# A change to a kernel

A Trainium2 kernel in raw Bass. Each change is traced through the code before it is run; then its result is given, and at the end why.

## The inputs

From the reference program:

~~~python
kernel_name = 'mk_conv_preact_d1_conv_nhwc384_r2_fe2ccc'
_drawn_inputs = setup_inputs
def setup_inputs(seed: int=0):
    np.random.seed(seed)
    _w = jnp.asarray
    def _rec_inputs():
        import jax
        import jax.numpy as jnp
        _gk = jax.random.key(seed)
        x = -0.0001204 + 0.9999 * jax.random.normal(jax.random.fold_in(_gk, 1), (8, 56, 88, 192), jnp.float32)
        return x
    x = _rec_inputs()
    def _L0_conv_setup():
        import jax, jax.numpy as jnp
        import numpy as np
        WH, WW = (7, 11)
        NUM_HEADS = 8
        key = jax.random.key(seed)
        ks = jax.random.split(key, 5)
        B, H, W, C = (8, 56, 88, 192)
        x = jax.random.normal(ks[0], (B, H, W, C), dtype=jnp.float32)
        s = 1.0 / np.sqrt(C)
        qkv_w = jax.random.normal(ks[1], (C, 3 * C), dtype=jnp.float32) * s
        qkv_b = jax.random.normal(ks[2], (3 * C,), dtype=jnp.float32) * 0.02
        proj_w = jax.random.normal(ks[3], (C, C), dtype=jnp.float32) * s
        proj_b = jax.random.normal(ks[4], (C,), dtype=jnp.float32) * 0.02
        return {'x': x, 'qkv_w': qkv_w, 'qkv_b': qkv_b, 'proj_w': proj_w, 'proj_b': proj_b}
    _L0_conv_all = _L0_conv_setup()
    _L0_conv_in = {k: v for k, v in _L0_conv_all.items() if k in ('qkv_w', 'qkv_b', 'proj_w', 'proj_b')}
    del _L0_conv_all
    return {'x': x, 'L0_conv_qkv_w': _L0_conv_in['qkv_w'], 'L0_conv_qkv_b': _L0_conv_in['qkv_b'], 'L0_conv_proj_w': _L0_conv_in['proj_w'], 'L0_conv_proj_b': _L0_conv_in['proj_b']}
def setup_inputs(seed=0):
    import zlib
    import numpy as np
    out = dict(_drawn_inputs(seed))
    spreads = {}
    factors = {'L0_conv_qkv_b': 2.72, 'L0_conv_proj_b': 2.989}
    for name, (base, spread) in spreads.items():
        noise = np.random.default_rng([zlib.crc32(name.encode()), seed]).standard_normal(out[name].shape)
        drawn = base * np.exp(spread * noise) if base else spread * noise
        out[name] = jnp.asarray(drawn.astype(out[name].dtype))
    for name, factor in factors.items():
        out[name] = (out[name] * factor).astype(out[name].dtype)
    return out
~~~

## The kernel

This version passes the check below. Parts that the changes do not touch are left out, as marked.

~~~python
import math
from contextlib import ExitStack
import concourse.bass as bass
from concourse import mybir
F32 = mybir.dt.float32
F32R = mybir.dt.float32r
F16 = mybir.dt.float16
ALU = mybir.AluOpType
ACT = mybir.ActivationFunctionType
AXIS = mybir.AxisListType
RMAX = bass.bass_isa.ReduceOp.max
BATCH, HEIGHT, WIDTH, CH = 8, 56, 88, 192
WIN_H, WIN_W = 7, 11
TOK = WIN_H * WIN_W
TOKE = TOK + 1
HEADS, HD = 8, 24
GROUPS, GCH = 32, 6
EPS = 1e-5
NWC = WIDTH // WIN_W
STRIPS = 2
ROWS = STRIPS * WIN_H
PART = ROWS * NWC
BLOCKS = BATCH * HEIGHT // ROWS
BLOCKS_IMG = HEIGHT // ROWS
WINS = STRIPS * NWC
PAIRS = WINS // 2
N_PAIRS = BLOCKS * PAIRS
TILES = WIN_W
COLS = WINS * TOK
CA, CB = 128, CH - 128
ROW_G, NG, NJ = 32, 4, 2
AUG = HD + 1
STEP_TILES = [(0, 2), (2, 2), (4, 2), (6, 1), (7, 1), (8, 1), (9, 1), (10, 1)]
BODY = 2
SLOTS = BODY * PAIRS
LAST_IT = BLOCKS // BODY - 1
PREP_LEAD = PAIRS + 2
X_LEAD = PAIRS + 1
O_LAG = 2
P_LAG = PAIRS + O_LAG
Y_LAG = PAIRS - 2
V_BUFS = 4
FULL = 128
PAD = FULL - TOK
AUG_ONE = 32768.0
MARGIN = 4.0
LOG_SHIFT = math.log(64.0)
A_HI, B_BOTH, A_LO = range(3)
def window_attention(nc, x, qkv_w, qkv_b, proj_w, proj_b, out):
    x_blk = x.rearrange("b (s r) (w c) d -> (b s) (r w) (c d)", r=ROWS, c=WIN_W)
    out_blk = out.rearrange("b (s r) (w c) d -> (b s) (r w) (c d)", r=ROWS, c=WIN_W)
    with ExitStack() as ctx:
        def sb(name, shape, dt=F32):
            return ctx.enter_context(nc.sbuf_tensor(name, shape, dt))
        def sem(name):
            return ctx.enter_context(nc.semaphore(name))
        ident = sb("ident", [128, 128])
        ident16 = sb("ident16", [128, 128], F16)
# ... lines 59 to 62 left out
        PARTS = ("hiA", "loA", "hiB", "loB")
        wqk = {k: sb(f"wqk_{k}", [128, 4, NG, ROW_G], F16) for k in PARTS}
        wv = {k: sb(f"wv_{k}", [128, CH], F16) for k in PARTS}
        wp = {k: sb(f"wp_{k}", [128, CH], F16) for k in PARTS}
# ... lines 67 to 69 left out
        bias_out = sb("bias_out", [PART, CH])
        big_parts, big_own, big = sb("big_parts", [128, 4, 3]), sb("big_own", [128, 4]), sb("big", [128, 4])
        big_inv = sb("big_inv", [128, 4])
        exp_scale, out_scale, exp_shift = sb("exp_scale", [128, 1]), sb("out_scale", [128, 1]), sb("exp_shift", [128, 1])
        HALF = 2 * WIN_W
        x_stat = [sb(f"x_stat{h}", [PART, HALF, CH]) for h in range(2)]
        stat6 = sb("stat6", [PART, 2, GROUPS, 6])
        mean_all, var_all = sb("mean_all", [PART, BATCH * GROUPS]), sb("var_all", [PART, BATCH * GROUPS])
        rstd_all, newton = sb("rstd_all", [PART, BATCH * GROUPS]), sb("newton", [PART, BATCH * GROUPS])
        st_dev, st_sq = sb("st_dev", [PART, 2, GROUPS, 2]), sb("st_sq", [PART, 2, GROUPS, 2])
        st_sum = sb("st_sum", [PART, GROUPS])
        x_norm = [sb(f"x_norm{p}", [PART, TILES, CH]) for p in range(2)]
        x_split = [sb(f"x_split{p}", [PART, TILES, 2 * CH], F16) for p in range(2)]
        y_blk = [sb(f"y_blk{p}", [PART, TILES, CH]) for p in range(2)]
        xT = [sb(f"xT{p}", [128, 3, COLS + PAD], F16) for p in range(2)]
        oT = [sb(f"oT{p}", [128, 3, TILES, PART], F16) for p in range(2)]
        def sb_qk(name):
            return sb(name, [128, 4 * TOKE + PAD], F16)
# ... lines 88 to 93 left out
        probs = sb("probs", [TOK, NG * 4 * TOK])
        p_hi = [sb(f"p_hi{p}", [TOK, NG * 4 * TOK + PAD], F16) for p in range(2)]
        p_lo = sb("p_lo", [TOK, NG * 4 * TOK + PAD], F16)
        recip = sb("recip", [TOK, 2 * HEADS, 1])
        o_sb = sb("o_sb", [TOK, 2, CH])
        o_split = sb("o_split", [TOK, 2, 2 * CH], F16)
        ps_s = ctx.enter_context(nc.psum_tensor("ps_s", [128, NG, 512], F32))
        ps_q = ctx.enter_context(nc.psum_tensor("ps_q", [128, 512], F32))
        ps_k = ctx.enter_context(nc.psum_tensor("ps_k", [128, 512], F32))
        ps_a = ctx.enter_context(nc.psum_tensor("ps_a", [128, 512], F32))
        ps_b = ctx.enter_context(nc.psum_tensor("ps_b", [128, 512], F32))
        ps_b16 = ps_b[:, :].bitcast(F16)
        pe_scores, pe_scoresT, pe_max = sem("pe_scores"), sem("pe_scoresT"), sem("pe_max_added")
        pe_q, pe_k, pe_v = sem("pe_q"), sem("pe_k"), sem("pe_v")
        pe_av, pe_oT, pe_proj, pe_xT = sem("pe_av"), sem("pe_oT"), sem("pe_proj"), sem("pe_xT")
        act_q, act_k, act_v, act_exp = sem("act_q"), sem("act_k"), sem("act_v"), sem("act_exp")
        act_o, act_xT = sem("act_o"), sem("act_xT")
        dve_max, dve_q, dve_k, dve_v = sem("dve_max"), sem("dve_q"), sem("dve_k"), sem("dve_v")
        dve_norm, dve_recip = sem("dve_norm"), sem("dve_recip")
        dve_oT, dve_out = sem("dve_oT"), sem("dve_out")
        pool_p, pool_o, pool_x, pool_y = sem("pool_p"), sem("pool_o"), sem("pool_x"), sem("pool_y")
# ... lines 115 to 117 left out
        pool_x_steps, pool_passed = sem("pool_x_steps"), sem("pool_passed")
# ... lines 119 to 125 left out
        def reach(eng, semaphore, count):
            if isinstance(count, int) and count <= 0:
                return
            eng.wait_ge(semaphore, count)
        def exists(index, limit=N_PAIRS):
            return not isinstance(index, int) or 0 <= index < limit
        def parity(s):
            return (s // PAIRS) % 2
        def slots(eng, slot):
            for s in range(-PREP_LEAD, SLOTS):
                slot(0, s)
            with eng.Fori(1, LAST_IT) as it:
                base = eng.snap(it * SLOTS)
                for s in range(SLOTS):
                    slot(base, s)
            for s in range(SLOTS + P_LAG + 1):
                slot(LAST_IT * SLOTS, s)
        def xT_tokens(buf, chunk, c):
            v = xT[buf][:, chunk, 0:COLS].rearrange("p (t w c r) -> p t w c r", t=STRIPS, w=NWC, c=WIN_W)
            return v[:, :, :, c, :]
        def xT_psum(chunk, c):
            at = (3 * c + chunk) * PART
            return ps_b16[:, at:at + PART].rearrange("p (t r w) -> p t w r", t=STRIPS, r=WIN_H)
        def oT_tokens(buf, chunk, pair):
            strip, w = 2 * pair // NWC, 2 * pair % NWC
            v = oT[buf][:, chunk, :, :].rearrange("p c (t r w) -> p t w c r", t=STRIPS, r=WIN_H)
            return v[:, strip, w:w + 2, :, :]
        def oT_psum(chunk):
            at = 2 * chunk * TOKE
            return ps_b16[:, at:at + 2 * TOKE].rearrange("p (w n) -> p w n", w=2)[:, :, 0:TOK]\
                .rearrange("p w (c r) -> p w c r", c=WIN_W)
        def scores(row0=0):
            return ps_s[row0:row0 + TOK, :, 0:4 * TOKE].rearrange("p g (a n) -> p g a n", a=4)[:, :, :, 0:TOK]
        def by_window(t, j):
            return t[:, 2 * j * TOKE:2 * (j + 1) * TOKE].rearrange("p (w n) -> p w n", w=2)[:, :, 0:TOK]
        block = ctx.enter_context(nc.Block())
        @block.sync
        def _(sp):
            sp.dma_start(wA[:, :], qkv_w[0:CA, :]).then_inc(dma_w, 16)
            sp.dma_start(wB[0:CB, :], qkv_w[CA:CH, :]).then_inc(dma_w, 16)
            sp.dma_start(wB[CB:128, :], qkv_w[CA:CH, :]).then_inc(dma_w, 16)
# ... lines 167 to 180 left out
            def load_half(b, h, reads):
                reach(sp, stat_read, reads)
                src = x_blk[bass.ds(b * BLOCKS_IMG + 2 * h, 2), :, :].rearrange("s p f -> p s f")
                sp.dma_start(x_stat[h][:, :, :].rearrange("p (s c) d -> p s (c d)", s=2), src)\
                    .then_inc(dma_stat[h], 16)
# ... lines 186 to 191 left out
            def load_x(c, par, count):
                reach(sp, pool_x, count)
                sp.dma_start(x_norm[par][:, :, :].rearrange("p c d -> p (c d)"), x_blk[c, :, :])\
                    .then_inc(dma_x[par], 16)
            def store_y(c, par, rows_done):
                reach(sp, dve_out, rows_done)
                sp.dma_start(out_blk[c, :, :], y_blk[par][:, :, :].rearrange("p c d -> p (c d)"))\
                    .then_inc(dma_out[par], 16)
            def load_y(c, par, stored):
                reach(sp, dma_out[par], stored)
                sp.dma_start(y_blk[par][:, :, :].rearrange("p c d -> p (c d)"), x_blk[c, :, :])\
                    .then_inc(dma_y[par], 16)
            def step(base, blk, c):
                now = base + blk * PAIRS
                par = blk % 2
                if exists(now + 2 * PAIRS):
                    load_x(c + 2, par, now + PAIRS)
                if exists(now - 2 * PAIRS):
                    store_y(c - 2, par, now - PAIRS)
                if exists(now):
                    load_y(c, par, base + (blk // 2) * 16)
# ... lines 213 to 224 left out
        def _(pool):
            nc.gpsimd.memset(ident[:, :], 0.0).then_inc(pool_const, 1)
            nc.gpsimd.memset(b_qk[:, :], 0.0).then_inc(pool_const, 1)
            nc.gpsimd.memset(zeros[:, :], 0.0).then_inc(pool_const, 1)
            nc.gpsimd.memset(aug[:, 0:2], 0.0).then_inc(pool_const, 1)
            nc.gpsimd.memset(aug[:, 2:4], AUG_ONE).then_inc(pool_const, 1)
            nc.gpsimd.memset(ones[:, :], 1.0).then_inc(pool_const, 1)
            pool.wait_ge(pool_const, 6)
            nc.gpsimd.affine_select(out=ident[:, :], in_=ident[:, :], compare_op=ALU.not_equal, fill=1.0,
                                    base=0, pattern=[[-1, 128]], channel_multiplier=1).then_inc(pool_const, 1)
            pool.wait_ge(weights_big, 1)
            nc.gpsimd.partition_all_reduce(big[:, :], big_own[:, :], 128, RMAX).then_inc(weights_big, 1)
            pool.wait_ge(stats_done, 1)
            pool.wait_ge(setup_done, 1)
            def passed(semaphore, count):
                reach(pool, semaphore, count)
                pool.sem_inc(pool_passed, 1)
            def of_group(table, b, n):
                row = table[:, bass.ds(b * GROUPS, GROUPS)]
                return row.unsqueeze(1).unsqueeze(3).broadcast_to([PART, n, GROUPS, GCH])
            def prepare_x(step, s, b):
                buf = parity(s)
                t0, n = STEP_TILES[s % PAIRS]
                x3, xs = x_norm[buf][:, t0:t0 + n, :], x_split[buf][:, t0:t0 + n, :]
                x4 = x3.rearrange("p c (g k) -> p c g k", k=GCH)
                nc.gpsimd.tensor_tensor(x4, x4, of_group(mean_all, b, n), ALU.subtract).then_inc(pool_x_steps, 1)
                passed(pool_x_steps, step * 3 + 1)
                nc.gpsimd.tensor_tensor(x4, x4, of_group(rstd_all, b, n), ALU.mult).then_inc(pool_x_steps, 1)
                passed(pool_x_steps, step * 3 + 2)
                nc.gpsimd.tensor_copy(xs[:, :, 0:CH], x3).then_inc(pool_x_steps, 1)
                reach(pool, pool_x_steps, step * 3 + 3)
                nc.gpsimd.tensor_tensor(xs[:, :, CH:2 * CA], x3[:, :, CA:CH], xs[:, :, CA:CH], ALU.subtract)
                nc.gpsimd.tensor_tensor(xs[:, :, 2 * CA:3 * CA], x3[:, :, 0:CA], xs[:, :, 0:CA], ALU.subtract)\
                    .then_inc(pool_x, 1)
            def slot(base, s, b_next):
                i = base + s
                if exists(i - O_LAG):
                    reach(pool, act_o, i - O_LAG + 1)
                    nc.gpsimd.tensor_tensor(o_split[:, :, CH:2 * CA], o_sb[:, :, CA:CH], o_split[:, :, CA:CH],
                                            ALU.subtract)
                    nc.gpsimd.tensor_tensor(o_split[:, :, 2 * CA:3 * CA], o_sb[:, :, 0:CA], o_split[:, :, 0:CA],
                                            ALU.subtract).then_inc(pool_o, 1)
                if exists(i - 1):
                    reach(pool, act_exp, i)
                    reach(pool, pe_av, i - 1)
                    nc.gpsimd.tensor_tensor(p_lo[:, 0:16 * TOK], probs[:, :], p_hi[(s - 1) % 2][:, 0:16 * TOK],
                                            ALU.subtract).then_inc(pool_p, 1)
                ahead = (s + PREP_LEAD) // PAIRS
                if exists(i + PREP_LEAD) and (s + PREP_LEAD) % PAIRS == 0:
                    reach(pool, dma_x[ahead % 2], base + 16 * (ahead // 2) + 16)
                    passed(pe_xT, i + PREP_LEAD - PAIRS)
                if exists(i - Y_LAG):
                    r = s - Y_LAG
                    t0, n = STEP_TILES[r % PAIRS]
                    buf = parity(r)
                    if r % PAIRS == 0:
                        reach(pool, dma_y[buf], base + (r // SLOTS) * 16 + 16)
                    y = y_blk[buf][:, t0:t0 + n, :]
                    bias = bias_out[:, :].unsqueeze(1).broadcast_to([PART, n, CH])
                    nc.gpsimd.tensor_tensor(y, y, bias, ALU.add).then_inc(pool_y, 1)
                if exists(i + PREP_LEAD):
                    prepare_x(i + PREP_LEAD, s + PREP_LEAD, b_next(ahead))
            for s in range(-PREP_LEAD, SLOTS):
# ... lines 288 to 293 left out
            for s in range(SLOTS + P_LAG + 1):
                slot(LAST_IT * SLOTS, s, lambda ahead: BATCH - 1)
        @block.scalar
        def _(act):
            act.wait_ge(dve_stat, 2 * BATCH + 1)
            nc.scalar.activation(rstd_all[:, :], var_all[:, :], ACT.Sqrt).then_inc(act_sqrt, 1)
            act.wait_ge(setup_done, 1)
            def slot(base, s):
                i = base + s
                if exists(i - O_LAG):
                    reach(act, dve_norm, i - O_LAG + 1)
                    reach(act, pe_oT, i - O_LAG)
                    nc.scalar.activation(o_split[:, :, 0:CH], o_sb[:, :, :], ACT.Copy).then_inc(act_o, 1)
                if exists(i + 1):
                    k_now, v_now = (s + 1) % 2, (s + 1) % V_BUFS
                    reach(act, pe_v, i + 2)
                    nc.scalar.activation(v_hi[v_now][:, :, 0:HD],
                                         ps_a[0:TOK, 0:2 * CH].rearrange("p (h d) -> p h d", d=HD),
                                         ACT.Copy).then_inc(act_v, 1)
                    reach(act, pe_k, i + 2)
                    for j in range(NJ):
                        last = nc.scalar.activation(by_window(k_hi[k_now], j), by_window(ps_k, j),
                                                    ACT.Identity, bias=b_qk[:, 2 + j:3 + j])
                    last.then_inc(act_k, 1)
                if exists(i + X_LEAD):
                    reach(act, pe_xT, i + X_LEAD + 1)
                    t0, n = STEP_TILES[(s + X_LEAD) % PAIRS]
                    for c in range(n):
                        for chunk in range(3):
                            last = nc.scalar.activation(xT_tokens(parity(s + X_LEAD), chunk, t0 + c),
                                                        xT_psum(chunk, c), ACT.Copy)
                    last.then_inc(act_xT, 1)
                if exists(i):
                    reach(act, pe_scoresT, i + 1)
                    reach(act, pool_p, i)
                    for dst in (probs[:, :], p_hi[s % 2][:, 0:16 * TOK]):
                        last = nc.scalar.activation(dst.rearrange("p (g a n) -> p g a n", g=NG, a=4), scores(),
                                                    ACT.Exp, bias=exp_shift[0:TOK, :], scale=exp_scale[0:TOK, :])
                    last.then_inc(act_exp, 1)
                if exists(i + 1):
                    reach(act, pe_q, i + 2)
                    for j in range(NJ):
                        last = nc.scalar.activation(by_window(q_hi, j), by_window(ps_q, j),
                                                    ACT.Identity, bias=b_qk[:, j:j + 1])
                    last.then_inc(act_q, 1)
            slots(act, slot)
        @block.vector
        def _(dve):
            chained = [0]
            def link(instruction):
                chained[0] += 1
                instruction.then_inc(setup_chain, 1)
                dve.wait_ge(setup_chain, chained[0])
            tt, ts = nc.vector.tensor_tensor, nc.vector.tensor_scalar
            for k in PARTS:
# ... lines 349 to 364 left out
            def magnitude(kind, n, t):
                return nc.vector.tensor_reduce(big_parts[:, kind, n:n + 1], t, AXIS.X, ALU.max,
                                               apply_absolute_value=True)
# ... lines 368 to 398 left out
            def spread(t):
                return t[:, :, :, :].rearrange("p a g e -> p (a g) e")[:, :, 0:HD]
            def heads(w):
                return w[:, 0:2 * CH].rearrange("p (h d) -> p h d", d=HD)
# ... lines 403 to 416 left out
            STEPS = 6
            def stats_of(b):
                done = [0]
                def step(instruction):
                    done[0] += 1
                    instruction.then_inc(stats_chain, 1)
                    dve.wait_ge(stats_chain, b * STEPS + done[0])
# ... lines 424 to 441 left out
            def stat_sum_view():
                return ps_b[0:PART, 0:4 * GROUPS].rearrange("p (h g e) -> p g h e", h=2, g=GROUPS)
            with dve.Fori(0, BATCH) as b:
                stats_of(b)
            nc.vector.nop().then_inc(dve_stat, 1)
            dve.wait_ge(act_sqrt, 1)
            link(nc.vector.reciprocal(rstd_all[:, :], rstd_all[:, :]))
            link(tt(newton[:, :], rstd_all[:, :], rstd_all[:, :], ALU.mult))
            link(tt(newton[:, :], newton[:, :], var_all[:, :], ALU.mult))
            link(ts(newton[:, :], newton[:, :], -0.5, 1.5, ALU.mult, ALU.add))
            tt(rstd_all[:, :], rstd_all[:, :], newton[:, :], ALU.mult).then_inc(stats_done, 1)
            nc.vector.nop().then_inc(setup_done, 1)
            def lo_part(dst, psum, hi, bias=None):
                if bias is None:
                    return tt(dst, psum, hi, ALU.subtract)
                return nc.vector.scalar_tensor_tensor(out=dst, in0=psum, scalar=bias, in1=hi,
                                                      op0=ALU.add, op1=ALU.subtract)
            def slot(base, s):
                i = base + s
                if exists(i - 1 - P_LAG):
                    r = s - 1 - P_LAG
                    t0, n = STEP_TILES[r % PAIRS]
                    reach(dve, pe_proj, i - P_LAG)
                    reach(dve, pool_y, i - P_LAG)
                    y = y_blk[parity(r)][:, t0:t0 + n, :]
                    nc.vector.scalar_tensor_tensor(
                        out=y, in0=ps_b[0:PART, 0:n * CH].rearrange("p (c d) -> p c d", d=CH),
                        scalar=out_scale[0:PART, :], in1=y, op0=ALU.mult, op1=ALU.add).then_inc(dve_out, 1)
                if exists(i):
                    reach(dve, pe_scores, i + 1)
                    nc.vector.tensor_reduce(neg_max[:, :, :, HD:HD + 1].rearrange("p a g e -> p g (a e)"),
                                            scores(), AXIS.X, ALU.max, negate=True).then_inc(dve_max, 1)
                if exists(i + 1):
                    v_now = (s + 1) % V_BUFS
                    reach(dve, act_v, i + 2)
                    lo_part(v_lo[v_now][:, :, 0:HD], ps_a[0:TOK, 0:2 * CH].rearrange("p (h d) -> p h d", d=HD),
                            v_hi[v_now][:, :, 0:HD]).then_inc(dve_v, 1)
                if exists(i):
                    reach(dve, pe_max, i + 1)
                    for j in range(NJ):
                        last = lo_part(by_window(q_lo, j), by_window(ps_q, j), by_window(q_hi, j), b_qk[:, j:j + 1])
                    last.then_inc(dve_q, 1)
                if exists(i + 1):
                    reach(dve, act_k, i + 2)
                    k_now = (s + 1) % 2
                    for j in range(NJ):
                        last = lo_part(by_window(k_lo[k_now], j), by_window(ps_k, j), by_window(k_hi[k_now], j),
                                       b_qk[:, 2 + j:3 + j])
                    last.then_inc(dve_k, 1)
                if exists(i - O_LAG):
                    o = s - O_LAG
                    reach(dve, pe_oT, i - O_LAG + 1)
                    for chunk in range(3):
                        last = nc.vector.tensor_copy(oT_tokens(parity(o), chunk, o % PAIRS), oT_psum(chunk))
                    last.then_inc(dve_oT, 1)
                if exists(i - 1):
                    reach(dve, pe_av, i)
                    reach(dve, pool_o, i - 1)
                    av = ps_a[0:TOK, 0:2 * HEADS * (HD + 1)].rearrange("p (h e) -> p h e", e=HD + 1)
                    nc.vector.reciprocal(recip[:, :, :], av[:, :, HD:HD + 1]).then_inc(dve_recip, 1)
                    reach(dve, dve_recip, i)
                    tt(o_sb[:, :, :].rearrange("p w (h d) -> p (w h) d", d=HD), av[:, :, 0:HD],
                       recip[:, :, :].broadcast_to([TOK, 2 * HEADS, HD]), ALU.mult).then_inc(dve_norm, 1)
            slots(dve, slot)
        @block.tensor
        def _(pe):
            mm = nc.tensor.matmul
            pe.wait_ge(setup_w, 1)
            mm(ps_a[0:PART, 0:CH], bvA_rep[:, :], pA[:, :], start=True, stop=False)
            mm(ps_a[0:PART, 0:CH], bvB_rep[:, :], pB[0:CB, :], start=False, stop=False)
            mm(ps_a[0:PART, 0:CH], ones[0:1, :], b_proj[:, :], start=False, stop=True).then_inc(pe_bias, 1)
            mean_v = stat6[:, :, :, :].rearrange("p h g (e t) -> p (h g) e t", e=2)[:, :, :, 1]
            with pe.Fori(0, BATCH) as b:
                pe.wait_ge(stat_read, b * 2 + 2)
                mm(ps_b[0:PART, 0:4 * GROUPS].rearrange("p (a e) -> p a e", e=2), ones[0:PART, :], mean_v,
                   start=True, stop=True).then_inc(pe_stat, 1)
                pe.wait_ge(dve_stat, b * 2 + 2)
                mm(ps_b[0:PART, 0:4 * GROUPS], ones[0:PART, :],
# ... lines 520 to 522 left out
            def products(dst, pairs, first=True, closes=True):
                for n, (lhsT, rhs) in enumerate(pairs):
                    last = mm(dst, lhsT, rhs, start=first and n == 0, stop=closes and n == len(pairs) - 1,
                              skip_group_check=True)
                return last
            def chunks(t, w, rows_are_tokens):
                both = ((t[:, A_HI, :], w["hiA"]), (t[:, A_HI, :], w["loA"]), (t[:, A_LO, :], w["hiA"]),
                        (t[:, B_BOTH, :], w["hiB"]), (t[0:CB, B_BOTH, :], w["loB"][0:CB, :]))
                return both if rows_are_tokens else tuple((b, a) for a, b in both)
            def qk_projection(bank, which, s, semaphore):
                at = 2 * (s % PAIRS) * TOK
                tokens = xT[parity(s)][:, :, at:at + 2 * TOK]
                for j in range(NJ):
                    w = {k: wqk[k][:, 2 * which + j, :, :].rearrange("p g e -> p (g e)") for k in PARTS}
                    last = products(by_window(bank, j), chunks(tokens, w, False), first=j == 0)
                last.then_inc(semaphore, 1)
            def rows(g):
                return slice(ROW_G * g, ROW_G * g + AUG)
            def slot(base, s):
# ... lines 542 to 554 left out
                if exists(i + 1):
                    if (s + 1) % PAIRS == 0:
                        reach(pe, act_xT, i + 1 + PAIRS)
# ... lines 558 to 578 left out
                if exists(i + X_LEAD):
                    reach(pe, dve_out, i - 1 - P_LAG + 1)
                    if not exists(i - 1 - P_LAG):
                        reach(pe, act_xT, i + X_LEAD)
                    x_step = s + X_LEAD
                    reach(pe, pool_x, i + X_LEAD + 1)
                    t0, n = STEP_TILES[x_step % PAIRS]
                    for c in range(n):
                        for chunk in range(3):
                            at = (3 * c + chunk) * PART
                            last = nc.tensor.transpose(ps_b16[:, at:at + PART],
                                                       x_split[parity(x_step)][:, t0 + c, chunk * 128:(chunk + 1) * 128],
                                                       ident16[0:PART, 0:PART])
                    last.then_inc(pe_xT, 1)
# ... lines 593 to 602 left out
                if exists(i - O_LAG):
                    reach(pe, pool_o, i - O_LAG + 1)
                    reach(pe, act_xT, min(i + X_LEAD + 1, N_PAIRS) if isinstance(i, int) else i + X_LEAD + 1)
                    if not exists(i + X_LEAD):
                        reach(pe, dve_out, i - 1 - P_LAG + 1)
                    for chunk in range(3):
                        for w in range(2):
                            at = (2 * chunk + w) * TOKE
                            last = nc.tensor.transpose(ps_b16[:, at:at + TOK],
                                                       o_split[:, w, chunk * 128:(chunk + 1) * 128],
                                                       ident16[0:TOK, 0:TOK])
                    last.then_inc(pe_oT, 1)
                if exists(i - 1):
                    reach(pe, pool_p, i)
                    reach(pe, dve_v, (i + 2) if exists(i + 1) else i)
                    v_now = (s - 1) % V_BUFS
                    for w in range(2):
                        for j in range(NJ):
                            for g in range(NG):
                                h, at = HEADS * w + NG * j + g, (4 * g + 2 * w + j) * TOK
                                last = products(ps_a[:, h * (HD + 1):(h + 1) * (HD + 1)], (
                                    (p_hi[(s - 1) % 2][:, at:at + FULL], v_hi[v_now][:, h, :]),
                                    (p_hi[(s - 1) % 2][:, at:at + FULL], v_lo[v_now][:, h, :]),
                                    (p_lo[:, at:at + FULL], v_hi[v_now][:, h, :])))
                    last.then_inc(pe_av, 1)
                if exists(i + 1):
                    reach(pe, dve_q, i + 1)
                    qk_projection(ps_q, 0, s + 1, pe_q)
                if exists(i - P_LAG):
                    reach(pe, dve_oT, min(i - O_LAG + 1, N_PAIRS) if isinstance(i, int) else i - O_LAG + 1)
                    if not exists(i - O_LAG):
                        reach(pe, dve_out, i - P_LAG)
                    r = s - P_LAG
                    t0, n = STEP_TILES[r % PAIRS]
                    for c in range(n):
                        weights = {k: wp[k][:, :] for k in PARTS}
                        last = products(ps_b[0:PART, c * CH:(c + 1) * CH],
                                        chunks(oT[parity(r)][:, :, t0 + c, :], weights, True))
                    last.then_inc(pe_proj, 1)
            slots(pe, slot)
def kernel(x, L0_conv_qkv_w, L0_conv_qkv_b, L0_conv_proj_w, L0_conv_proj_b):
    import numpy as np
    import concourse.bacc as bacc
    from concourse.bass_utils import run_bass_kernel_spmd
    nc = bacc.Bacc("TRN2", target_bir_lowering=False, num_devices=1)
    given = {"x": x, "qkv_w": L0_conv_qkv_w, "qkv_b": L0_conv_qkv_b, "proj_w": L0_conv_proj_w, "proj_b": L0_conv_proj_b}
    arrays = {f"in_{name}": np.ascontiguousarray(a) for name, a in given.items()}
    args = [nc.dram_tensor(name, a.shape, mybir.dt.from_np(a.dtype), kind="ExternalInput").ap()
            for name, a in arrays.items()]
    out = nc.dram_tensor("out", (BATCH, HEIGHT, WIDTH, CH), F32, kind="ExternalOutput").ap()
    window_attention(nc, *args, out)
    result = run_bass_kernel_spmd(nc, [arrays], core_ids=[0])
    return result.results[0]["out"]
~~~

## The check

Each version is built for the chip and then run in the instruction-level simulator with its race detector on. The run must end, and the outputs must be finite and agree with the reference within bounds. A version can fail by a data race, a semaphore race, a deadlock, NaN or inf, wrong values, a read of memory that it has not written, or a refusal by the build. The simulator fills memory that was never written with NaN and refuses most reads of bytes that still belong to an earlier tile. The race detector takes semaphore waits and drains, with what follows from them, as order. Queue order serves between TensorE's matmuls and transposes, except in the row-tile case below; on another engine it does not order a compute instruction's write after an earlier compute instruction's read, whatever the distance. It also counts as data races, when nothing orders them, two engines on one PSUM bank and 32-partition quadrant, reads included; two matmuls from different row tiles of one tiling mode into one bank and quadrant; and two Pool instructions in which different Q7 cores both read or both write the same 16 partitions, the cores being counted from each operand's start partition. A wait on an engine's compute instruction covers its earlier compute instructions. Most reads of SBUF or PSUM bytes last written under another tensor's name are refused, padding included.

## Change 1, to the kernel above

~~~diff
--- before.py
+++ after.py
@@ -34,7 +34,8 @@
 BODY = 2
 SLOTS = BODY * PAIRS
 LAST_IT = BLOCKS // BODY - 1
-PREP_LEAD = PAIRS + 2
+NORM_LEAD = PAIRS + 3
+SPLIT_LEAD = PAIRS + 2
 X_LEAD = PAIRS + 1
 O_LAG = 2
 P_LAG = PAIRS + O_LAG
@@ -107,15 +108,15 @@
         pe_q, pe_k, pe_v = sem("pe_q"), sem("pe_k"), sem("pe_v")
         pe_av, pe_oT, pe_proj, pe_xT = sem("pe_av"), sem("pe_oT"), sem("pe_proj"), sem("pe_xT")
         act_q, act_k, act_v, act_exp = sem("act_q"), sem("act_k"), sem("act_v"), sem("act_exp")
-        act_o, act_xT = sem("act_o"), sem("act_xT")
+        act_p, act_o, act_oT, act_x = sem("act_p"), sem("act_o"), sem("act_oT"), sem("act_x")
         dve_max, dve_q, dve_k, dve_v = sem("dve_max"), sem("dve_q"), sem("dve_k"), sem("dve_v")
         dve_norm, dve_recip = sem("dve_norm"), sem("dve_recip")
-        dve_oT, dve_out = sem("dve_oT"), sem("dve_out")
+        dve_xT, dve_out = sem("dve_xT"), sem("dve_out")
         pool_p, pool_o, pool_x, pool_y = sem("pool_p"), sem("pool_o"), sem("pool_x"), sem("pool_y")
         dma_x = [sem(f"dma_x{p}") for p in range(2)]
         dma_y = [sem(f"dma_y{p}") for p in range(2)]
         dma_out = [sem(f"dma_out{p}") for p in range(2)]
-        pool_x_steps, pool_passed = sem("pool_x_steps"), sem("pool_passed")
+        pool_centred, pool_norm, pool_passed = sem("pool_centred"), sem("pool_norm"), sem("pool_passed")
         dma_w, dma_bqk, dma_stat = sem("dma_w"), sem("dma_bqk"), [sem("dma_stat0"), sem("dma_stat1")]
         pool_const, setup_w = sem("pool_const"), sem("setup_w")
         weights_big = sem("weights_big")
@@ -132,14 +133,17 @@
         def parity(s):
             return (s // PAIRS) % 2
         def slots(eng, slot):
-            for s in range(-PREP_LEAD, SLOTS):
+            for s in range(-NORM_LEAD, SLOTS):
                 slot(0, s)
             with eng.Fori(1, LAST_IT) as it:
                 base = eng.snap(it * SLOTS)
                 for s in range(SLOTS):
                     slot(base, s)
-            for s in range(SLOTS + P_LAG + 1):
+            for s in range(SLOTS + P_LAG):
                 slot(LAST_IT * SLOTS, s)
+        def x_step(bufs, s):
+            t0, n = STEP_TILES[s % PAIRS]
+            return bufs[parity(s)][:, t0:t0 + n, :]
         def xT_tokens(buf, chunk, c):
             v = xT[buf][:, chunk, 0:COLS].rearrange("p (t w c r) -> p t w c r", t=STRIPS, w=NWC, c=WIN_W)
             return v[:, :, :, c, :]
@@ -242,56 +246,50 @@
             def of_group(table, b, n):
                 row = table[:, bass.ds(b * GROUPS, GROUPS)]
                 return row.unsqueeze(1).unsqueeze(3).broadcast_to([PART, n, GROUPS, GCH])
-            def prepare_x(step, s, b):
-                buf = parity(s)
-                t0, n = STEP_TILES[s % PAIRS]
-                x3, xs = x_norm[buf][:, t0:t0 + n, :], x_split[buf][:, t0:t0 + n, :]
-                x4 = x3.rearrange("p c (g k) -> p c g k", k=GCH)
-                nc.gpsimd.tensor_tensor(x4, x4, of_group(mean_all, b, n), ALU.subtract).then_inc(pool_x_steps, 1)
-                passed(pool_x_steps, step * 3 + 1)
-                nc.gpsimd.tensor_tensor(x4, x4, of_group(rstd_all, b, n), ALU.mult).then_inc(pool_x_steps, 1)
-                passed(pool_x_steps, step * 3 + 2)
-                nc.gpsimd.tensor_copy(xs[:, :, 0:CH], x3).then_inc(pool_x_steps, 1)
-                reach(pool, pool_x_steps, step * 3 + 3)
-                nc.gpsimd.tensor_tensor(xs[:, :, CH:2 * CA], x3[:, :, CA:CH], xs[:, :, CA:CH], ALU.subtract)
-                nc.gpsimd.tensor_tensor(xs[:, :, 2 * CA:3 * CA], x3[:, :, 0:CA], xs[:, :, 0:CA], ALU.subtract)\
-                    .then_inc(pool_x, 1)
-            def slot(base, s, b_next):
+            def slot(base, s, image):
                 i = base + s
+                if exists(i - 1):
+                    reach(pool, act_p, i)
+                    reach(pool, pe_av, i - 1)
+                    nc.gpsimd.tensor_tensor(p_lo[:, 0:16 * TOK], probs[:, :], p_hi[(s - 1) % 2][:, 0:16 * TOK],
+                                            ALU.subtract).then_inc(pool_p, 1)
                 if exists(i - O_LAG):
                     reach(pool, act_o, i - O_LAG + 1)
                     nc.gpsimd.tensor_tensor(o_split[:, :, CH:2 * CA], o_sb[:, :, CA:CH], o_split[:, :, CA:CH],
                                             ALU.subtract)
                     nc.gpsimd.tensor_tensor(o_split[:, :, 2 * CA:3 * CA], o_sb[:, :, 0:CA], o_split[:, :, 0:CA],
                                             ALU.subtract).then_inc(pool_o, 1)
-                if exists(i - 1):
-                    reach(pool, act_exp, i)
-                    reach(pool, pe_av, i - 1)
-                    nc.gpsimd.tensor_tensor(p_lo[:, 0:16 * TOK], probs[:, :], p_hi[(s - 1) % 2][:, 0:16 * TOK],
-                                            ALU.subtract).then_inc(pool_p, 1)
-                ahead = (s + PREP_LEAD) // PAIRS
-                if exists(i + PREP_LEAD) and (s + PREP_LEAD) % PAIRS == 0:
+                if exists(i + SPLIT_LEAD):
+                    reach(pool, act_x, i + SPLIT_LEAD + 1)
+                    x3, xs = x_step(x_norm, s + SPLIT_LEAD), x_step(x_split, s + SPLIT_LEAD)
+                    nc.gpsimd.tensor_tensor(xs[:, :, CH:2 * CA], x3[:, :, CA:CH], xs[:, :, CA:CH], ALU.subtract)
+                    nc.gpsimd.tensor_tensor(xs[:, :, 2 * CA:3 * CA], x3[:, :, 0:CA], xs[:, :, 0:CA], ALU.subtract)\
+                        .then_inc(pool_x, 1)
+                ahead = (s + NORM_LEAD) // PAIRS
+                if exists(i + NORM_LEAD) and (s + NORM_LEAD) % PAIRS == 0:
                     reach(pool, dma_x[ahead % 2], base + 16 * (ahead // 2) + 16)
-                    passed(pe_xT, i + PREP_LEAD - PAIRS)
                 if exists(i - Y_LAG):
                     r = s - Y_LAG
-                    t0, n = STEP_TILES[r % PAIRS]
-                    buf = parity(r)
                     if r % PAIRS == 0:
-                        reach(pool, dma_y[buf], base + (r // SLOTS) * 16 + 16)
-                    y = y_blk[buf][:, t0:t0 + n, :]
-                    bias = bias_out[:, :].unsqueeze(1).broadcast_to([PART, n, CH])
+                        reach(pool, dma_y[parity(r)], base + (r // SLOTS) * 16 + 16)
+                    y = x_step(y_blk, r)
+                    bias = bias_out[:, :].unsqueeze(1).broadcast_to([PART, STEP_TILES[r % PAIRS][1], CH])
                     nc.gpsimd.tensor_tensor(y, y, bias, ALU.add).then_inc(pool_y, 1)
-                if exists(i + PREP_LEAD):
-                    prepare_x(i + PREP_LEAD, s + PREP_LEAD, b_next(ahead))
-            for s in range(-PREP_LEAD, SLOTS):
+                if exists(i + NORM_LEAD):
+                    n = STEP_TILES[(s + NORM_LEAD) % PAIRS][1]
+                    x4 = x_step(x_norm, s + NORM_LEAD).rearrange("p c (g k) -> p c g k", k=GCH)
+                    b = image(ahead)
+                    nc.gpsimd.tensor_tensor(x4, x4, of_group(mean_all, b, n), ALU.subtract).then_inc(pool_centred, 1)
+                    passed(pool_centred, i + NORM_LEAD + 1)
+                    nc.gpsimd.tensor_tensor(x4, x4, of_group(rstd_all, b, n), ALU.mult).then_inc(pool_norm, 1)
+            for s in range(-NORM_LEAD, SLOTS):
                 slot(0, s, lambda ahead: ahead // BLOCKS_IMG)
             with pool.Fori(1, LAST_IT) as it:
                 base = pool.snap(it * SLOTS)
                 b_now, b_after = pool.snap(it // 2), pool.snap((it + 1) // 2)
                 for s in range(SLOTS):
                     slot(base, s, lambda ahead: b_now if ahead < BODY else b_after)
-            for s in range(SLOTS + P_LAG + 1):
+            for s in range(SLOTS + P_LAG):
                 slot(LAST_IT * SLOTS, s, lambda ahead: BATCH - 1)
         @block.scalar
         def _(act):
@@ -300,9 +298,14 @@
             act.wait_ge(setup_done, 1)
             def slot(base, s):
                 i = base + s
+                if exists(i - O_LAG - 1):
+                    o = s - O_LAG - 1
+                    reach(act, pe_oT, i - O_LAG)
+                    for chunk in range(3):
+                        last = nc.scalar.activation(oT_tokens(parity(o), chunk, o % PAIRS), oT_psum(chunk), ACT.Copy)
+                    last.then_inc(act_oT, 1)
                 if exists(i - O_LAG):
                     reach(act, dve_norm, i - O_LAG + 1)
-                    reach(act, pe_oT, i - O_LAG)
                     nc.scalar.activation(o_split[:, :, 0:CH], o_sb[:, :, :], ACT.Copy).then_inc(act_o, 1)
                 if exists(i + 1):
                     k_now, v_now = (s + 1) % 2, (s + 1) % V_BUFS
@@ -315,27 +318,27 @@
                         last = nc.scalar.activation(by_window(k_hi[k_now], j), by_window(ps_k, j),
                                                     ACT.Identity, bias=b_qk[:, 2 + j:3 + j])
                     last.then_inc(act_k, 1)
-                if exists(i + X_LEAD):
-                    reach(act, pe_xT, i + X_LEAD + 1)
-                    t0, n = STEP_TILES[(s + X_LEAD) % PAIRS]
-                    for c in range(n):
-                        for chunk in range(3):
-                            last = nc.scalar.activation(xT_tokens(parity(s + X_LEAD), chunk, t0 + c),
-                                                        xT_psum(chunk, c), ACT.Copy)
-                    last.then_inc(act_xT, 1)
                 if exists(i):
                     reach(act, pe_scoresT, i + 1)
                     reach(act, pool_p, i)
-                    for dst in (probs[:, :], p_hi[s % 2][:, 0:16 * TOK]):
-                        last = nc.scalar.activation(dst.rearrange("p (g a n) -> p g a n", g=NG, a=4), scores(),
-                                                    ACT.Exp, bias=exp_shift[0:TOK, :], scale=exp_scale[0:TOK, :])
-                    last.then_inc(act_exp, 1)
+                    nc.scalar.activation(probs[:, :].rearrange("p (g a n) -> p g a n", g=NG, a=4), scores(),
+                                         ACT.Exp, bias=exp_shift[0:TOK, :], scale=exp_scale[0:TOK, :])\
+                        .then_inc(act_exp, 1)
                 if exists(i + 1):
                     reach(act, pe_q, i + 2)
                     for j in range(NJ):
                         last = nc.scalar.activation(by_window(q_hi, j), by_window(ps_q, j),
                                                     ACT.Identity, bias=b_qk[:, j:j + 1])
                     last.then_inc(act_q, 1)
+                if exists(i):
+                    reach(act, act_exp, i + 1)
+                    reach(act, pe_av, i - 1)
+                    nc.scalar.activation(p_hi[s % 2][:, 0:16 * TOK], probs[:, :], ACT.Copy).then_inc(act_p, 1)
+                if exists(i + NORM_LEAD):
+                    reach(act, pool_norm, i + NORM_LEAD + 1)
+                    x_s = s + NORM_LEAD
+                    nc.scalar.activation(x_step(x_split, x_s)[:, :, 0:CH], x_step(x_norm, x_s), ACT.Copy)\
+                        .then_inc(act_x, 1)
             slots(act, slot)
         @block.vector
         def _(dve):
@@ -458,15 +461,6 @@
                                                       op0=ALU.add, op1=ALU.subtract)
             def slot(base, s):
                 i = base + s
-                if exists(i - 1 - P_LAG):
-                    r = s - 1 - P_LAG
-                    t0, n = STEP_TILES[r % PAIRS]
-                    reach(dve, pe_proj, i - P_LAG)
-                    reach(dve, pool_y, i - P_LAG)
-                    y = y_blk[parity(r)][:, t0:t0 + n, :]
-                    nc.vector.scalar_tensor_tensor(
-                        out=y, in0=ps_b[0:PART, 0:n * CH].rearrange("p (c d) -> p c d", d=CH),
-                        scalar=out_scale[0:PART, :], in1=y, op0=ALU.mult, op1=ALU.add).then_inc(dve_out, 1)
                 if exists(i):
                     reach(dve, pe_scores, i + 1)
                     nc.vector.tensor_reduce(neg_max[:, :, :, HD:HD + 1].rearrange("p a g e -> p g (a e)"),
@@ -481,6 +475,14 @@
                     for j in range(NJ):
                         last = lo_part(by_window(q_lo, j), by_window(ps_q, j), by_window(q_hi, j), b_qk[:, j:j + 1])
                     last.then_inc(dve_q, 1)
+                if exists(i - P_LAG):
+                    r = s - P_LAG
+                    reach(dve, pe_proj, i - P_LAG + 1)
+                    reach(dve, pool_y, i - P_LAG + 1)
+                    y = x_step(y_blk, r)
+                    nc.vector.scalar_tensor_tensor(
+                        out=y, in0=ps_b[0:PART, 0:STEP_TILES[r % PAIRS][1] * CH].rearrange("p (c d) -> p c d", d=CH),
+                        scalar=out_scale[0:PART, :], in1=y, op0=ALU.mult, op1=ALU.add).then_inc(dve_out, 1)
                 if exists(i + 1):
                     reach(dve, act_k, i + 2)
                     k_now = (s + 1) % 2
@@ -488,12 +490,14 @@
                         last = lo_part(by_window(k_lo[k_now], j), by_window(ps_k, j), by_window(k_hi[k_now], j),
                                        b_qk[:, 2 + j:3 + j])
                     last.then_inc(dve_k, 1)
-                if exists(i - O_LAG):
-                    o = s - O_LAG
-                    reach(dve, pe_oT, i - O_LAG + 1)
-                    for chunk in range(3):
-                        last = nc.vector.tensor_copy(oT_tokens(parity(o), chunk, o % PAIRS), oT_psum(chunk))
-                    last.then_inc(dve_oT, 1)
+                if exists(i + X_LEAD):
+                    reach(dve, pe_xT, i + X_LEAD + 1)
+                    t0, n = STEP_TILES[(s + X_LEAD) % PAIRS]
+                    for c in range(n):
+                        for chunk in range(3):
+                            last = nc.vector.tensor_copy(xT_tokens(parity(s + X_LEAD), chunk, t0 + c),
+                                                         xT_psum(chunk, c))
+                    last.then_inc(dve_xT, 1)
                 if exists(i - 1):
                     reach(dve, pe_av, i)
                     reach(dve, pool_o, i - 1)
@@ -554,7 +558,7 @@
                     last.then_inc(pe_scores, 1)
                 if exists(i + 1):
                     if (s + 1) % PAIRS == 0:
-                        reach(pe, act_xT, i + 1 + PAIRS)
+                        reach(pe, dve_xT, i + 1 + PAIRS)
                     reach(pe, dve_norm, i - 1)
                     if not exists(i - 2):
                         reach(pe, dve_v, i + 1)
@@ -576,20 +580,18 @@
                                       neg_max[:, 2 * w + j, :, :].rearrange("p g e -> p (g e)"), ident_aug[:, :],
                                       start=False, stop=True, skip_group_check=True)
                     last.then_inc(pe_max, 1)
-                if exists(i + X_LEAD):
-                    reach(pe, dve_out, i - 1 - P_LAG + 1)
-                    if not exists(i - 1 - P_LAG):
-                        reach(pe, act_xT, i + X_LEAD)
-                    x_step = s + X_LEAD
-                    reach(pe, pool_x, i + X_LEAD + 1)
-                    t0, n = STEP_TILES[x_step % PAIRS]
+                if exists(i - P_LAG):
+                    if exists(i - O_LAG - 1):
+                        reach(pe, act_oT, i - O_LAG)
+                    else:
+                        reach(pe, dve_out, i - P_LAG)
+                    r = s - P_LAG
+                    t0, n = STEP_TILES[r % PAIRS]
                     for c in range(n):
-                        for chunk in range(3):
-                            at = (3 * c + chunk) * PART
-                            last = nc.tensor.transpose(ps_b16[:, at:at + PART],
-                                                       x_split[parity(x_step)][:, t0 + c, chunk * 128:(chunk + 1) * 128],
-                                                       ident16[0:PART, 0:PART])
-                    last.then_inc(pe_xT, 1)
+                        weights = {k: wp[k][:, :] for k in PARTS}
+                        last = products(ps_b[0:PART, c * CH:(c + 1) * CH],
+                                        chunks(oT[parity(r)][:, :, t0 + c, :], weights, True))
+                    last.then_inc(pe_proj, 1)
                 if exists(i):
                     reach(pe, dve_q, i + 1)
                     for w in range(2):
@@ -600,18 +602,24 @@
                                     last = mm(ps_s[:, g, at:at + TOK], k[rows(g), a:a + FULL], q[rows(g), a:a + TOK],
                                               start=n == 0, stop=n == 2)
                     last.then_inc(pe_scoresT, 1)
-                if exists(i - O_LAG):
-                    reach(pe, pool_o, i - O_LAG + 1)
-                    reach(pe, act_xT, min(i + X_LEAD + 1, N_PAIRS) if isinstance(i, int) else i + X_LEAD + 1)
-                    if not exists(i + X_LEAD):
-                        reach(pe, dve_out, i - 1 - P_LAG + 1)
-                    for chunk in range(3):
-                        for w in range(2):
-                            at = (2 * chunk + w) * TOKE
-                            last = nc.tensor.transpose(ps_b16[:, at:at + TOK],
-                                                       o_split[:, w, chunk * 128:(chunk + 1) * 128],
-                                                       ident16[0:TOK, 0:TOK])
-                    last.then_inc(pe_oT, 1)
+                if exists(i + X_LEAD):
+                    reach(pe, dve_out, i - P_LAG + 1)
+                    if not exists(i - P_LAG):
+                        reach(pe, act_oT, i - O_LAG)
+                        reach(pe, dve_xT, i + X_LEAD)
+                    x_s = s + X_LEAD
+                    reach(pe, pool_x, i + X_LEAD + 1)
+                    t0, n = STEP_TILES[x_s % PAIRS]
+                    for c in range(n):
+                        for chunk in range(3):
+                            at = (3 * c + chunk) * PART
+                            last = nc.tensor.transpose(ps_b16[:, at:at + PART],
+                                                       x_split[parity(x_s)][:, t0 + c, chunk * 128:(chunk + 1) * 128],
+                                                       ident16[0:PART, 0:PART])
+                    last.then_inc(pe_xT, 1)
+                if exists(i + 1):
+                    reach(pe, dve_q, i + 1)
+                    qk_projection(ps_q, 0, s + 1, pe_q)
                 if exists(i - 1):
                     reach(pe, pool_p, i)
                     reach(pe, dve_v, (i + 2) if exists(i + 1) else i)
@@ -625,20 +633,19 @@
                                     (p_hi[(s - 1) % 2][:, at:at + FULL], v_lo[v_now][:, h, :]),
                                     (p_lo[:, at:at + FULL], v_hi[v_now][:, h, :])))
                     last.then_inc(pe_av, 1)
-                if exists(i + 1):
-                    reach(pe, dve_q, i + 1)
-                    qk_projection(ps_q, 0, s + 1, pe_q)
-                if exists(i - P_LAG):
-                    reach(pe, dve_oT, min(i - O_LAG + 1, N_PAIRS) if isinstance(i, int) else i - O_LAG + 1)
-                    if not exists(i - O_LAG):
-                        reach(pe, dve_out, i - P_LAG)
-                    r = s - P_LAG
-                    t0, n = STEP_TILES[r % PAIRS]
-                    for c in range(n):
-                        weights = {k: wp[k][:, :] for k in PARTS}
-                        last = products(ps_b[0:PART, c * CH:(c + 1) * CH],
-                                        chunks(oT[parity(r)][:, :, t0 + c, :], weights, True))
-                    last.then_inc(pe_proj, 1)
+                if exists(i - O_LAG):
+                    reach(pe, pool_o, i - O_LAG + 1)
+                    if exists(i + X_LEAD):
+                        reach(pe, dve_xT, i + X_LEAD + 1)
+                    else:
+                        reach(pe, dve_out, i - P_LAG + 1)
+                    for chunk in range(3):
+                        for w in range(2):
+                            at = (2 * chunk + w) * TOKE
+                            last = nc.tensor.transpose(ps_b16[:, at:at + TOK],
+                                                       o_split[:, w, chunk * 128:(chunk + 1) * 128],
+                                                       ident16[0:TOK, 0:TOK])
+                    last.then_inc(pe_oT, 1)
             slots(pe, slot)
 def kernel(x, L0_conv_qkv_w, L0_conv_qkv_b, L0_conv_proj_w, L0_conv_proj_b):
     import numpy as np
~~~

### Trace

1. The diff, in order.
   - Constants: `PREP_LEAD` 10 becomes `NORM_LEAD` 11 and `SPLIT_LEAD` 10. `PAIRS` is 8, `X_LEAD` 9, `P_LAG` 10, `N_PAIRS` 256, `LAST_IT` 15.
   - Semaphores: `act_xT`, `dve_oT`, `pool_x_steps` go; `act_p`, `act_oT`, `act_x`, `dve_xT`, `pool_centred`, `pool_norm` come.
   - `slots`: starts at -11, tail is one slot shorter. `x_step` helper slices `x_norm`, `x_split`, `y_blk`.
   - Pool: p_lo before o_split; `x_norm` normalised for pair i+11, split for pair i+10; the fp16 copy and the `pe_xT` wait go.
   - ACT: takes the `oT` copy of pair i-3, makes `p_hi` from `probs`, writes the hi half of `x_split`; loses `xT`.
   - DVE: y for pair i-10 moves after q_lo; takes the `xT` copy of pair i+9.
   - PE: projection i-10 moves before scoresT, x transposes after it, q projection before av, o transposes last; waits on `ps_b` change.

2. Can two users meet in `ps_b`? PE order in a slot is proj(i-10), xT(i+9), oT(i-2); readers are DVE y, DVE xT, ACT oT. Middle trip i=20: proj of pair 10 waits `act_oT` >= 18, so the oT of pair 17, transposed in slot 19, has been read. Transposes of x 29 wait `dve_out` >= 11, so y of pair 10 has read. Transposes of o 18 wait `dve_xT` >= 30, so x 29 has been read. Each writer has the full count of the previous reader, and each reader waits on its writer's count.

3. Edges of the same bank. For i=-9 the waits are zero or below, but `pool_x` >= 1 follows `stats_done` and `setup_done`, after the statistics used `ps_b`. For i=3, with no projection, xT waits `act_oT` >= 1 and `dve_xT` >= 12: pair 0 of o and pair 11 of x are out. At i=2, o 0 waits `dve_xT` >= 12, x 11. At i=10, proj 0 waits `act_oT` >= 8. At i=246 the last x transpose runs; at 247, o 245 waits `dve_out` >= 238, y of 237, just projected. At i=258, proj 248 waits `act_oT` >= 256; at 259, `exists(256)` is false, so `dve_out` >= 249, y of 248. The last slot is 240+25=265, proj and y of 255. Every `reach` on the bank has a matching increment.

4. Is `oT` complete before a projection, which reads a column tile across a whole block? For r=8k, i=8k+10 and `act_oT` >= 8k+8 covers pairs 8k to 8k+7. Overwrite: pair 8k+16 is written in ACT slot 8k+19 after `pe_oT` >= 8k+17, issued in PE slot 8k+18, past the last projection (8k+7) in slot 8k+17. PE matmuls complete in program order, as the Trainium skill says under TensorE. Safe both ways.

5. Is `xT` complete, and not overwritten early? At s=-1 PE waits `dve_xT` >= 8, steps 0 to 7. At s=7 it waits 16, and x 15 was transposed in slot 6. Overwrite: pair 16 is written by DVE in slot 7 behind `pe_xT` >= 17; block 0's last q projection (pair 7) was in PE slot 6, ahead of that transpose. The q projection in slot 7 is pair 8, the other buffer. Nothing stale is read.

6. Does removing `passed(pe_xT, ...)` expose `x_split`? ACT writes hi of pair i+11; its slice was last used by pair i-5. At i=5 that is pair 16 over pair 0, transposed in PE slot -9. ACT in slot 5 has already passed `pe_q` >= 7. Pool read pair 0's hi in slot -10, and ACT waits `pool_norm` >= 17. Pool then writes the lo parts behind `act_x`. The old wait is carried by others.

7. `x_norm`: subtract, `pool_centred` wait, mult with `pool_norm`, ACT copy behind `pool_norm` >= i+12, split one slot later behind `act_x` >= i+12. The split's read of Pool's own mult is ordered through ACT. The count at i=-11 is 1 for both, one per pair, so no drift. The DMA of block c+2 waits `pool_x` >= 8c+8, after both ACT and Pool have read block c. At s=5, `ahead` is 2 and the wait is base+32 on `dma_x[0]`: load number it+2 of that parity, right. That load needs the split of pair 8c+7 in slot 8c-3; Pool needs it in slot 8c+5. Images: ahead 1 gives it//2, ahead 2 and 3 give (it+1)//2; both equal (2it+ahead)//4.

8. `probs` and `p_hi`. Exp(i) overwrites `probs` behind `pool_p` >= i, and Pool's step waited `act_p` >= i, so both readers of pair i-1 are done. The copy waits `act_exp` >= i+1, an own-engine read after write with a wait. `p_hi[s % 2]` was read by av(i-2) and Pool p(i-2): `pe_av` >= i-1 and `pool_p` >= i cover them. PE av(i-1) waits `pool_p` >= i, which follows `act_p`. Rounding `probs` to fp16 keeps the hi/lo split valid. The Trainium skill's ScalarE page has copy in every table set.

9. `o_split`: ACT's `pe_oT` wait moved into the `exists(i - O_LAG - 1)` block, so it is absent at i=2, where the count was 0 anyway. For i=3 to 257 it precedes the o_split write. Pool's lo writes follow `act_o`. `o_sb` is rewritten behind `pool_o`, which covers ACT's read too.

10. Is there a cycle? In slot i:
    - ACT opens on `pe_oT` from PE slot i-1 and `dve_norm` from DVE slot i-1.
    - PE proj needs only that ACT opening. DVE q_lo comes before y, so it gives PE scoresT its `dve_q`.
    - DVE y frees PE xT; DVE k_lo needs ACT k_hi, which ACT reaches before exp.
    - Pool's p_lo needs `act_p` of ACT slot i-1 and feeds av; av feeds norm.
    - ACT closes on `pool_norm` of Pool slot i, whose split needs `act_x` of ACT slot i-1.
    - PE oT needs Pool's o part, behind ACT's early o copy.
    
    No edge points forward. SP's store of block c-2 needs `dve_out` >= 8c-8, y in DVE slot 8c+1; `load_y(c)` is needed in Pool slot 8c+6. It closes.

11. q projection before av: `ps_q` and q_hi are protected by `dve_q` >= i+1 and scoresT(i) ahead of it. av keeps `dve_v` for `ps_a`. PE's opening waits in slot are partly left out; the printed `act_exp` change only shortens its meaning to exp, the sole ACT reader of `ps_s` in the loop.

12. Legality. ACT and DVE both read PSUM at 2-byte dtypes, which the Trainium skill's PSUM page allows; outputs are SBUF. The access patterns keep their former dims. Pool touches SBUF only, from partition 0, so Q7 cores keep their partitions. `x_step` as a PE local was renamed `x_s`, so the helper is not shadowed. Semaphores grow by three.

13. Weighing: no fault found. The riskiest new access is ACT's write into `x_split` without the former `pe_xT` wait, closed by ACT's `reach(act, pe_q, i + 2)` and PE program order. Next is `ps_b` shared by ACT and DVE in swapped roles, closed by `reach(pe, act_oT, i - O_LAG)` and `reach(pe, dve_xT, i + X_LEAD + 1)`. The forecast is a pass, with residual doubt on the lines left out.

Verdict before the run: it passes the check (chance of passing: 87 in 100).

### Result

The version failed with a data race.

~~~text
PsumBankConflict: PSUM bank conflict (core 0): PE WRITE(ps_a) and the earlier DVE READ(ps_a) both use PSUM bank 6, partitions 0-31, and nothing orders them: the earlier instruction is DVE instruction #3992 and engine PE is only synchronized with DVE instructions through #3990.
Prior Instruction I-3491 : DVE TensorTensor wait:S[dve_recip]>=255 out=[dt.float32@o_sb_set:[[384, 77], [1, 384]]] in=[dt.float32@ps_a_set:[[512, 77], [25, 16], [1, 24]], dt.float32@recip_set:[[16, 77], [1, 16], [0, 24]]] op=AluOpType.mult  update:S[dve_norm]++1
Current Instruction I-12046 :  PE Matmult wait:S[dve_v]>=256 out=[dt.float32@ps_a_set:[[512, 128], [1, 25]]] in=[dt.float16@v_hi3_set:[[400, 77], [1, 25]], dt.float16@p_hi1_set:[[1283, 77], [1, 128]]] start_tensor_calc=True stop_tensor_calc=False tile_size=(128, 128) tile_position=(0, 0) 
~~~

## Trying a fix

The PE write waiting `dve_v` >= 256, with `v_hi3` and `p_hi1`, is av of pair 255 in slot 256. The DVE read waiting `dve_recip` >= 255 is the normalisation of pair 254 in slot 255, the 255th `dve_norm`. PE's `dve_norm` >= i-1 stands under `exists(i + 1)`, so slots 255 and 256 lack it. Formerly the o transposes preceded av, and `pool_o` >= 255, through `act_o`, implied that normalisation. The change moved them behind av. Slot 255 remains covered, because `dve_q` >= 256 follows the normalisation of pair 253; slot 256 has no scoresT. A repair can supply `dve_norm` >= i-1 before av whenever the V-projection wait is absent. Putting it in the av block keeps the new PE order. No other printed `ps_a` or `ps_b` tail wait shows this slip.

~~~diff
--- before.py
+++ after.py
@@ -624,4 +624,6 @@
                     reach(pe, pool_p, i)
                     reach(pe, dve_v, (i + 2) if exists(i + 1) else i)
+                    if not exists(i + 1):
+                        reach(pe, dve_norm, i - 1)
                     v_now = (s - 1) % V_BUFS
                     for w in range(2):
~~~

Slot 256 now waits `dve_norm` >= 255, so both DVE reads of pair 254 in `ps_a` precede av of pair 255; slot 255 waits for 254. The normalisation of pair 254 needs `pe_av` >= 255 and `pool_o` >= 254, both from slot 255, so no cycle appears. The loop body is unchanged. The later tail slots were recounted without another fault; the left-out lines keep a small doubt. Chance of passing: 91 in 100.

The patched version passed the check.

The pass confirms the order that the check demanded; the patched version was not run on a chip. The patch cures the fault: av of pair 255 can no longer start before the normalisation of pair 254 has read `ps_a`. It gives up only that unsafe overlap and keeps the change's new block order. In slot 255 the added wait is already implied, and in slot 256 the `dve_v` wait is redundant. That the left-out lines hold no further wait was assumed.

## Why change 1 failed

The deciding rule is in the check and on the Trainium skill's PSUM page: a PE write and a DVE read of one bank and quadrant need an order. Before the change Pool supplied it a second time, doing o_split, behind `act_o`, ahead of `p_lo`, on which av waits; the change reversed that too. On a chip overlap raises `PSUM_COLLISION` and can corrupt the read; whether timing makes them overlap was not run.

The trace in hindsight. Step 11 went wrong: "av keeps `dve_v` for `ps_a`". It assumed that the unchanged wait still guarded the bank, and never ran slot 256, where the count it asks for was already met two DVE slots earlier.

Step 1 listed "p_lo before o_split" and "o transposes last", but no step asked which `ps_a` order those positions had supplied. Step 10 used the new order only to look for a cycle. Steps 2 and 3 did run the tail, but for `ps_b` alone, so step 13's "no fault found" rested on a bank whose tail was unchecked.

To carry over. When a software pipeline's blocks are reordered on any engine, list the waits that used to precede each writer of a shared buffer or PSUM bank, with what they implied. Then rerun every such buffer and bank, those whose own lines did not change included, in the edge slots where a guard such as `exists(i)` or `exists(i + 1)` changes its value.
